# A change to a kernel

A Trainium2 kernel in raw Bass. Each change is traced through the code before it is run; then its result is given, and at the end why.

## The inputs

From the reference program:

~~~python
kernel_name = 'mk_conv_preact_d4_conv_nchw8_r4_8d78a8'
~~~

The reference program's inputs, by name, type and shape:

~~~text
x: float32 [4, 8, 256, 256]
L0_conv_weight: float32 [8, 8, 3, 3]
L0_conv_bias: float32 [8]
L1_conv_weight: float32 [8, 8, 3, 3]
L1_conv_bias: float32 [8]
L2_conv_w1: float32 [8, 256, 1024]
L2_conv_b1: float32 [8, 1024]
L2_conv_w2: float32 [8, 1024, 256]
L2_conv_b2: float32 [8, 256]
L3_conv_weight: float32 [8, 8, 3, 3]
L3_conv_bias: float32 [8]
~~~

## The kernel

This version passes the check below. Parts that the changes do not touch are left out, as marked.

~~~python
from contextlib import ExitStack
import concourse.bass as bass
from concourse import mybir
ALU = mybir.AluOpType
ACT = mybir.ActivationFunctionType
F32 = mybir.dt.float32
F16 = mybir.dt.float16
U32 = mybir.dt.uint32
ds = bass.ds
P = 128
NB, NC, NH, NW = 4, 8, 256, 256
R = 8
W2 = 2
HALF_P = NC * R
NT = NH // R
NJ = NW // W2
IMG = NT * NJ
CH = 512
NCH = IMG // CH
TC = CH // NJ
NPR = NCH // 2
QUAD = 4
NQ = NCH // QUAD
PITCH = NJ + 2
GROUP = 2 * R * W2
EPS = 1e-5
NE, NF = 8, 1024
LAST = NE - 2
ENDING = ((LAST, 0, LAST), (LAST + 1, 0, LAST + 1), (LAST, 1, LAST + 2), (LAST + 1, 1, LAST + 3))
FT = NF // P
DH = W2
NPAIR = NB // 2
TT = 2 * NT
XS, WS, HS = 64.0, 256.0, 16.0
HK = 48
KH = HK + 1
ABOVE, BELOW, THIRD, DEAL = 0, 1, 2, 3
SIDE, EDGE, CWN = P, P + HALF_P, P + 2 * HALF_P
RING = 5
G_RING = 4
G2_BANK, TR_BANK, STAT_BANK = 4, 6, 5
L3_STAT_BANK = (2, 6)
LAST_OUT = ((4, 5), (1, 2))
# ... lines 44 to 47 left out
HCH = CH // 2
WARM_UP = 8
WARM_TILES = 16
THIRDS_BY_ACT = ((10, 0), (10, 1), (11, 0), (11, 1))
RSTD_STEPS = 3
HALO_HALF = 128
X0_CUTS = (0, 3, 5, 7, 8)
PRODUCTS = ((0, 0), (1, 0), (0, 1))
def pieces(g):
    if g == 0:
        return [(0, 1), (1, 1), (2, 2), (4, 1), (5, 1), (6, 2)]
    return [(0, 2), (2, 2), (4, 1), (5, 1), (6, 2)]
PIECES = [(g, i, n) for g in range(12) for i, n in pieces(g)]
PIECE_OF = {(g, i + k): m for m, (g, i, n) in enumerate(PIECES) for k in range(n)}
FIRST_PIECE = {g: PIECE_OF[g, 0] for g in range(12)}
FULL_BY_DVE, LOW_BY_DVE = PIECE_OF[0, 2], PIECE_OF[0, QUAD]
ORDER = [("c", g, i) for g in range(8) for i in range(NCH)]
# ... lines 65 to 70 left out
X_NEW_AT = {k: n + 1 for n, k in enumerate(ORDER)}
PREPARED = {(6, 0, 1): (0, 1), (6, QUAD, 0): (2, 3), (6, QUAD, 1): (4, 5),
            (7, 0, 0): (6, 7), (7, 0, 1): (8, 9), (7, QUAD, 0): (10, 11),
            (7, QUAD, 1): (14, 15)}
IN_LAST_TILES = (12, 13)
POOL_LOW = (3, 5, 7, 9, 11, 13)
EARLY_SUMS = 6
HI_BY_ACT = (1, 3, 5, 6, 7)
def low_by_dve(m):
    return m - sum(k < m for k in POOL_LOW)
def stat_of_step(g):
    return g if g < 8 else g + 4
def image_of_step(g):
    return g % 4
SLOTS = 3
SLOT = [g % SLOTS for g in range(8)] + [g % SLOTS for g in range(4)]
HAD = [max((f for f in range(g) if SLOT[f] == SLOT[g]), default=None) for g in range(12)]
USES = [SLOT[:g].count(SLOT[g]) for g in range(12)]
def bass_program(nc, x, consts, ones, cw, w1, w2, out):
    ctx = ExitStack()
    def at(name, offset, shape, dt):
        return nc.alloc_sbuf_tensor_at(name, shape, dt, offset=offset)
    def sem(name):
        return nc.alloc_semaphore(name)
    base = (nc.sbuf_base + 31) // 32 * 32
    X_OFF = base
    XY_OFF = X_OFF + NB * IMG * 4
    XN_OFF = XY_OFF + NB * IMG * 4
    XN_SLOT = 2 * NT * PITCH * 2
    HALO_OFF = XN_OFF + 2 * XN_SLOT
    CW_OFF = HALO_OFF + 2 * XN_SLOT
    SCR_OFF = CW_OFF + 3 * 2 * CWN * 2
    C_OFF = SCR_OFF + 2 * 2 * CH * 4
    X = at("X", X_OFF, [P, NB * IMG], F32)
    XT = at("XT", XY_OFF, [P, NPAIR, TT, DH, NC, 2, R], F16)
    YT = at("YT", XY_OFF, [P, NPAIR, TT, DH, NC, R], F32)
    XN = [at(f"XN{s}", XN_OFF + s * XN_SLOT, [P, 2, NT, PITCH], F16) for s in range(2)]
    HALO = [at(f"HALO{s}", HALO_OFF + s * XN_SLOT, [P, 2, NT, PITCH], F16) for s in range(2)]
    THIRD_OFF = XY_OFF + 3 * IMG * 4 - 2 * XN_SLOT
    XN.append(at("XN2", THIRD_OFF, [P, 2, NT, PITCH], F16))
    HALO.append(at("HALO2", THIRD_OFF + XN_SLOT, [P, 2, NT, PITCH], F16))
    HID = [at(f"HID{p}", XN_OFF + p * XN_SLOT, [P, 2, FT, CH], F16) for p in range(NPAIR)]
    W1F = at("W1F", HALO_OFF, [P, DH * NF], F32)
    W1S = at("W1S", HALO_OFF + DH * NF * 4, [P, 2, DH * NF], F16)
    W2F = at("W2F", HALO_OFF + XN_SLOT, [P, FT * NW], F32)
    W2S = at("W2S", HALO_OFF + XN_SLOT + FT * NW * 4, [P, 2, FT * NW], F16)
    PRE = at("PRE", XY_OFF + 3 * IMG * 4, [P, NCH, CH], F32)
    PRE3 = at("PRE3", XN_OFF + XN_SLOT, [P, NCH, CH], F32)
    CWF = at("CWF", XY_OFF, [P, 3, CWN], F32)
    CWT = at("CWT", CW_OFF, [P, 2, 3, CWN], F16)
    SCR = at("SCR", SCR_OFF, [P, 2, 2 * CH], F32)
    o = C_OFF
    CONST = at("CONST", o, [P, 2 * P + (FT + DH) * NE], F32); o += (2 * P + (FT + DH) * NE) * 4
    ST = at("ST", o, [P, 4, NCH, 6], F32); o += 4 * NCH * 6 * 4
    MV = at("MV", o, [P, 16, 2], F32); o += 16 * 2 * 4
    SM = at("SM", o, [P, 16, 5], F32); o += 16 * 5 * 4
    SC = at("SC", o, [P, 16, 2], F32); o += 16 * 2 * 4
    RS = at("RS", o, [P, 8], F32); o += 32
    assert o <= nc.sbuf_usable_end, (o, nc.sbuf_usable_end)
    IDF, GRP, BT = CONST[:, 0:P], CONST[:, P:2 * P], CONST[:, 2 * P:]
    HALF = RS[:, 2:3]
    PS = nc.alloc_psum_tensor("PS", [P, 8 * CH], F32)
    def bank(k, p0=0, p1=P):
        if isinstance(k, int):
            return PS[p0:p1, k * CH:(k + 1) * CH]
        return PS[p0:p1, ds(k * CH, CH)]
    def conv_bank(q):
        return q % RING if q < 8 * NCH else L3_BANKS[q - 8 * NCH]
    def stat_psum(n, col):
        k = 0 if n == 13 else L3_STAT_BANK[n - 14] if n > 13 else STAT_BANK
        return PS[:, k * CH + col:k * CH + col + 1]
    def pre(m):
        return PRE[:, m % NCH] if m < 3 * NCH else PRE3[:, m % NCH]
    def xt_part(m, part):
        b, j = m // NCH, m % NCH
        tt = (b % 2) * NT + j * TC
        return XT[:, b // 2, tt:tt + TC, :, :, part, :].rearrange("p t h c r -> p (t h c) r")
    def tr_bank(m):
        return bank(TR_BANK + m % 2).rearrange("p (k r) -> p k r", r=R)
    def yt_part(e, p, dh):
        if isinstance(e, int):
            return YT[:, p, :, dh, e, :]
        return YT[:, p, :, dh, ds(e, 1), :].rearrange("p t e r -> p t (e r)")
    def x_chunk(b, i, n=1):
        return X[:, b * IMG + i * CH:b * IMG + (i + n) * CH]
# ... lines 156 to 185 left out
    pre_mm = sem("pre_mm")
    xt_hi = sem("xt_hi")
    xt_lo = sem("xt_lo")
    xt_whole, xt_lo_pool = sem("xt_whole"), sem("xt_lo_pool")
    w1_hi, w1_ok = sem("w1_hi"), sem("w1_ok")
    w1_first = sem("w1_first")
# ... lines 192 to 199 left out
    def shifted_rows(queue, s, rows, src_rows, by, t0, nt, shift, signal):
        run = (nt - 1) * PITCH + NJ
        src = XN[s][src_rows].rearrange("p k t j -> p k (t j)")
        n = src.shape[0]
        dst = HALO[s][rows:rows + DEAL * (n - 1) + 1:DEAL].rearrange("p k t j -> p k (t j)")
        f = (t0 + by) * PITCH + 1 + shift
        queue.dma_start(dst[:, :, t0 * PITCH:t0 * PITCH + run], src[:, :, f:f + run]
                        ).then_inc(signal, 16)
    def neighbours(t0, t1):
        return ((0, R - 1, -1, max(t0, 1), t1), (1, 0, 1, t0, min(t1, NT - 1)))
    def halo_columns(queue, s, t0, t1, signal, which=(0, 1)):
        for below, row, by, u0, u1 in [neighbours(t0, t1)[k] for k in which]:
            for half in range(2):
                shifted_rows(queue, s, half * HALF_P + (BELOW if below else ABOVE),
                             slice(row, P, R), by, u0, u1 - u0, 0, signal)
    def halo_thirds(queue, s, t0, t1, signal, which=(0, 1)):
        for below, row, by, u0, u1 in [neighbours(t0, t1)[k] for k in which]:
            for half in range(2):
                w = 1 - half
                shifted_rows(queue, s, half * HALF_P + THIRD + DEAL * NC * below,
                             slice(w * HALF_P + row, (w + 1) * HALF_P, R),
                             by, u0, u1 - u0, -1 if w == 1 else 1, signal)
    block = ctx.enter_context(nc.Block())
    @block.sync
    def _(sp):
        def load_image(b, t0, t1, signal):
            sp.dma_start(X[:, b * IMG + t0 * NJ:b * IMG + t1 * NJ], x[b][:, t0 * NJ:t1 * NJ]
                         ).then_inc(signal, 16)
# ... lines 228 to 251 left out
        def load_ones(s):
            rows = HALO[s][HK:HK + HALF_P + 1:HALF_P, 0].rearrange("p t j -> p (t j)")
            sp.wait_ge(zero_ok[s], 4)
            sp.dma_start(rows, ones).then_inc(ones_in[s], 16)
        def load_w1(e):
            if e > 0:
                sp.wait_ge(w1_ok, e)
            sp.dma_start(W1F[:], w1[e if e < NE else e - 2]).then_inc(w1_in, 16)
        def load_w2(e):
            if e > 0:
                sp.wait_ge(w2_ok, e)
            sp.dma_start(W2F[:], w2[e if e < NE else e - 2]).then_inc(w2_in, 16)
# ... lines 264 to 286 left out
        def store(b, i, n=2):
            sp.wait_ge(x_new, X_NEW_AT["c", 8 + b, i + n - 1])
            sp.dma_start(out[b][:, i * CH:(i + n) * CH], x_chunk(b, i, n)).then_inc(out_done, 16)
        def store_half(b, i):
            store(b, i)
            store(b, i + 2)
# ... lines 293 to 302 left out
        halos(11)
        store(NB - 1, 0)
        store(NB - 1, 4, 1)
        store(NB - 1, 6, 1)
        sp.wait_ge(out_done, 16 * (NPR * NB + 2))
    @block.gpsimd
    def _(pool):
        def zero_halo(s, nth):
            for k, p0 in enumerate((0, HALF_P)):
                pool.memset(HALO[s][p0:p0 + HK, :, 0:NT:NT - 1], 0.0).then_inc(zero_ok[s], 1)
                pool.wait_ge(zero_ok[s], 2 * nth + k + 1)
        def zero_pads(s, nth):
            pool.memset(XN[s][:, :, :, 0:PITCH:PITCH - 1], 0.0).then_inc(pads_ok[s], 1)
            pool.wait_ge(pads_ok[s], nth + 1)
        def scale_and_bias(n):
            pool.wait_ge(var_ok, 2 * (n + 1))
            r0, t = RS[:, 0:1], RS[:, 1:2]
            pool.tensor_tensor(r0, SM[:, n, 2:3], HALF, ALU.pow).then_inc(rstd_ok, 1)
            pool.wait_ge(rstd_ok, RSTD_STEPS * n + 1)
            pool.tensor_scalar(t, r0, r0, SM[:, n, 4:5], ALU.mult, ALU.mult).then_inc(rstd_ok, 1)
            pool.wait_ge(rstd_ok, RSTD_STEPS * n + 2)
            pool.tensor_scalar(SC[:, n, 0:1], t, 1.5 * XS, r0, ALU.add, ALU.mult
                               ).then_inc(rstd_ok, 1)
            pool.wait_ge(rstd_ok, RSTD_STEPS * n + 3)
            pool.tensor_tensor(SC[:, n, 1:2], SM[:, n, 3:4], SC[:, n, 0:1], ALU.mult
                               ).then_inc(norm_ok, 1)
# ... lines 329 to 343 left out
        def low_parts(g, first=0, last=None):
            for k in range(len(pieces(g)))[first:last]:
                if FIRST_PIECE[g] + k != LOW_BY_DVE:
                    low_part(FIRST_PIECE[g] + k)
        def pre_chunk(m):
            b, j = m // NCH, m % NCH
            if NCH <= m < 3 * NCH:
                pool.wait_ge(pre_mm, m - NCH + 1)
            if m == 3 * NCH:
                pool.wait_ge(conv_mm, 2 * NCH * 8)
            pool.wait_ge(norm_ok, 8 + b + 1)
            pool.tensor_scalar(pre(m), x_chunk(b, j), SC[:, 8 + b, 0:1], SC[:, 8 + b, 1:2],
                               ALU.mult, ALU.add).then_inc(pre_ok, 1)
# ... lines 357 to 381 left out
        low_parts(7, 3)
        def xt_low(m):
            k = POOL_LOW.index(m)
            pool.wait_ge(xt_whole, k + 1)
            pool.wait_ge(xt_hi, m + 1)
            pool.tensor_tensor(xt_part(m, 1), SCR[:, k % 2, 0:CH], xt_part(m, 0), ALU.subtract
                               ).then_inc(xt_lo_pool, 1)
        for j in range(2, NCH):
            pre_chunk(j)
        scale_and_bias(9)
        for j in range(0, NCH, 2):
            xt_low(3 + j)
            pre_chunk(NCH + j)
            pre_chunk(NCH + j + 1)
        scale_and_bias(10)
        xt_low(11)
        xt_low(13)
        for j in range(NCH):
            pre_chunk(2 * NCH + j)
# ... lines 401 to 424 left out
    def _(act):
# ... lines 426 to 446 left out
            act.activation(SCR[:, m % 2, 0:n * CH], src, ACT.Identity,
                           bias=SC[:, k, 1:2], scale=SC[:, k, 0:1]
                           ).then_inc(xn_ok, 2 if m == FULL_BY_DVE + 1 else 1)
        def slot_free(g):
            act.wait_ge(norm_ok, stat_of_step(g) + 1)
            if HAD[g] is not None:
                s, f = SLOT[g], HAD[g]
                act.wait_ge(conv_mm, 2 * NCH * (f + 1))
                act.wait_ge(halo_a[s], HALO_HALF * USES[g])
                act.wait_ge(halo_b[s], HALO_HALF * USES[g])
            if g == 8:
                act.wait_ge(hid_ok, NE * NPAIR * FT)
            if g == 8:
                act.wait_ge(g2_mm, 4 * (NE - 1) + 2)
            if g == 9:
                act.wait_ge(g2_mm, 4 * NE + 2)
            if g == 10:
                act.wait_ge(ty_mm, 3 * NCH)
        def normalise(g):
            slot_free(g)
            for k in range(len(pieces(g))):
                normalise_piece(FIRST_PIECE[g] + k)
        def xt_high(m):
            act.wait_ge(pre_mm, m + 1)
            act.copy(xt_part(m, 0), tr_bank(m)).then_inc(xt_hi, 1)
            if m in POOL_LOW:
                k = POOL_LOW.index(m)
                if k == 0:
                    act.wait_ge(lo_ok, FIRST_PIECE[8])
                elif k >= 2:
                    act.wait_ge(xt_lo_pool, k - 1)
                act.copy(SCR[:, k % 2, 0:CH], bank(TR_BANK + m % 2)).then_inc(xt_whole, 1)
        def split_high(src, dst, landed, made, e):
            act.wait_ge(landed, 16 * e + 16)
            act.activation(dst[:, 0], src[:], ACT.Copy, scale=WS).then_inc(made, 1)
        def gelu(e, ft, a):
            act.wait_ge(g1_mm, a + 1)
            act.activation(SCR[:, ft % 2, 0:CH], bank(ft % G_RING), ACT.Gelu,
                           bias=BT[:, ds(e * FT + ft, 1)], scale=1.0 / (XS * WS)
                           ).then_inc(gelu_ok, 1)
        def first_hidden():
            for ft in range(FT):
                if ft == 0:
                    act.wait_ge(xt_lo_pool, len(POOL_LOW))
                elif ft >= 2:
                    act.wait_ge(hid_ok, ft - 1)
                gelu(0, ft, ft)
                if ft in HI_BY_ACT:
                    act.wait_ge(gelu_ok, ft + 1)
                    act.activation(HID[0][:, 0, ft], SCR[:, ft % 2, 0:CH], ACT.Copy, scale=HS
                                   ).then_inc(first_hi, 1)
                if ft == 1:
                    split_high(W2F, W2S, w2_in, w2_hi, 0)
        def hidden(e, p):
            for ft in range(FT):
                act.wait_ge(hid_ok, e * 16 + p * FT + (ft - 1))
                gelu(e, ft, e * 16 + p * FT + ft)
        def next_w1(e):
            act.wait_ge(g1_mm, e * 16)
            split_high(W1F, W1S, w1_in, w1_hi, e)
        def result(e, p, dh):
            act.wait_ge(g2_mm, e * 4 + (p * DH + dh + 1))
            act.activation(
                yt_part(e, p, dh),
                bank(G2_BANK + dh).rearrange("p (t r) -> p t r", r=R),
                ACT.Identity, bias=BT[:, ds(e * DH + (NE * FT + dh), 1)],
                scale=1.0 / (HS * WS)).then_inc(yt_ok, 1)
        def results(e):
            for p in range(NPAIR):
                for dh in range(DH):
                    result(e, p, dh)
        act.wait_ge(cw_in, 16)
        act.activation(CWT[:, 0], CWF[:], ACT.Copy, scale=WS).then_inc(cw_hi, 1)
        act.activation(SCR[:, 1, 0:3 * CWN], CWF[:].rearrange("p l k -> p (l k)"), ACT.Copy,
                       scale=WS).then_inc(cw_whole, 1)
        act.wait_ge(cst_in, 16)
        slot_free(0)
        for k in range(6):
            normalise_piece(k)
        for g in range(1, 8):
            normalise(g)
        for m in range(2 * NCH):
            xt_high(m)
            if m == NCH + 1:
                split_high(W1F, W1S, w1_in, w1_hi, 0)
        first_hidden()
        for m in range(2 * NCH, NB * NCH):
            xt_high(m)
            if m == 3 * NCH:
                result(0, 0, 0)
        result(0, 0, 1)
        hidden(0, 1)
        next_w1(1)
        result(0, 1, 0)
        result(0, 1, 1)
        def expert(e):
            act.wait_ge(g2_mm, e * 4)
            split_high(W2F, W2S, w2_in, w2_hi, e)
            with act.Fori(0, NPAIR) as p:
                hidden(e, p)
        with act.Fori(1, LAST) as e:
            expert(e)
            next_w1(e + 1)
            results(e)
        def ending_hidden(k):
            e, p, load = ENDING[k]
            act.wait_ge(g2_mm, 4 * LAST + 2 * k)
            split_high(W2F, W2S, w2_in, w2_hi, load)
            for ft in range(FT):
                a = 16 * LAST + FT * k + ft
                act.wait_ge(hid_ok, a - 1)
                gelu(e, ft, a)
                if p == 1:
                    act.wait_ge(gelu_ok, a + 1)
                    act.activation(HID[k % 2][:, 0, ft], SCR[:, ft % 2, 0:CH], ACT.Copy, scale=HS
                                   ).then_inc(hid_hi, 1)
            if k + 1 < len(ENDING):
                act.wait_ge(g1_mm, 16 * LAST + FT * (k + 1))
                split_high(W1F, W1S, w1_in, w1_hi, load + 1)
        def ending_result(k, dh):
            e, p, _ = ENDING[k]
            act.wait_ge(g2_mm, 4 * LAST + 2 * k + dh + 1)
            act.activation(
                yt_part(e, p, dh),
                bank(G2_BANK + dh).rearrange("p (t r) -> p t r", r=R),
                ACT.Identity, bias=BT[:, e * DH + NE * FT + dh:e * DH + NE * FT + dh + 1],
                scale=1.0 / (HS * WS)).then_inc(yt_ok, 1)
        def last_result(im, dh):
            e, p, _ = ENDING[3]
            act.wait_ge(g2_mm, 4 * NE - 2 + 2 * im + dh + 1)
            act.activation(
                YT[:, p, im * NT:(im + 1) * NT, dh, e, :],
                bank(LAST_OUT[im][dh])[:, 0:HCH].rearrange(
                    "p (t r) -> p t r", r=R),
                ACT.Identity, bias=BT[:, e * DH + NE * FT + dh:e * DH + NE * FT + dh + 1],
                scale=1.0 / (HS * WS)).then_inc(yt_ok, 1)
        for k in range(len(ENDING) - 1):
            ending_hidden(k)
            for dh in range(DH):
                ending_result(k, dh)
        ending_hidden(3)
# ... lines 588 to 592 left out
        for k in range(2, 5):
            normalise_piece(FIRST_PIECE[8] + k)
        for dh in range(DH):
            last_result(1, dh)
        def store(b, i, n=2):
            act.wait_ge(x_new, X_NEW_AT["c", 8 + b, i + n - 1])
            act.dma_start(out[b][:, i * CH:(i + n) * CH], x_chunk(b, i, n)
                          ).then_inc(out_done, 16)
        def last_thirds(g, half):
            s = SLOT[g]
            act.wait_ge(pads_ok[s], 2)
            act.wait_ge(zero_ok[s], 4)
            act.wait_ge(conv_mm, 2 * NCH * (HAD[g] + 1))
            act.wait_ge(lo_ok, PIECE_OF[g, NCH - 1 if half else QUAD] + 1)
            halo_thirds(act, s, half * NT // 2, (half + 1) * NT // 2, (halo_a, halo_b)[half][s])
# ... lines 608 to 613 left out
        store(2, 6)
        store(NB - 1, 2)
        store(NB - 1, 5, 1)
        store(NB - 1, 7, 1)
    @block.vector
    def _(dve):
        bn_count = [0]
        def stats_chunk(n, src, slot):
            dve.bn_stats(ST[:, n % 4, slot], src).then_inc(bn_ok, 1)
            bn_count[0] += 1
        def aggregate(n):
            dve.wait_ge(bn_ok, bn_count[0])
            dve.bn_aggr(MV[:, n], ST[:, n % 4].rearrange("p c s -> p (c s)")
                        ).then_inc(mv_ok, 1)
        def deviation(n):
            dve.wait_ge(mean_mm, n + 1)
            mean = stat_psum(n, 0)
            dve.tensor_tensor(SM[:, n, 0:1], MV[:, n, 0:1], mean, ALU.subtract
                              ).then_inc(dev_ok, 1)
            dve.tensor_scalar(SM[:, n, 3:4], mean, -1.0, None, ALU.mult).then_inc(dev_ok, 1)
            dve.wait_ge(dev_ok, 2 * n + 2)
            dve.scalar_tensor_tensor(out=SM[:, n, 1:2], in0=SM[:, n, 0:1],
                                     scalar=SM[:, n, 0:1], in1=MV[:, n, 1:2],
                                     op0=ALU.mult, op1=ALU.add).then_inc(spread_ok, 1)
        def variance(n):
            dve.wait_ge(var_mm, n + 1)
            dve.tensor_scalar(SM[:, n, 2:3], stat_psum(n, 1), EPS, None, ALU.add
                              ).then_inc(var_ok, 1)
            dve.tensor_scalar(SM[:, n, 4:5], stat_psum(n, 1), EPS, -0.5 * XS, ALU.add, ALU.mult
                              ).then_inc(var_ok, 1)
        def input_stats(b, i):
            if b == 0:
                if i in X0_CUTS:
                    dve.wait_ge(x0_in[X0_CUTS.index(i)], 16)
            elif b == 1:
                dve.wait_ge(x1_in[i // 4], 16)
            else:
                dve.wait_ge(x2_in if b == 2 else x3_in, 16)
            stats_chunk(b, x_chunk(b, i), i)
        def conv_update(g, i):
            q, xc = NCH * g + i, x_chunk(image_of_step(g), i)
            dve.wait_ge(conv_mm, 4 * (q // 2 + 1))
            dve.scalar_tensor_tensor(out=xc, in0=bank(conv_bank(q)), scalar=1.0 / (XS * WS),
                                     in1=xc, op0=ALU.mult, op1=ALU.add).then_inc(x_new, 1)
        def conv_stats(g, i):
            dve.wait_ge(x_new, X_NEW_AT["c", g, i])
            stats_chunk(4 + g, x_chunk(image_of_step(g), i), i)
        def xt_low(m):
            if m in POOL_LOW:
                return
            dve.wait_ge(xt_hi, m + 1)
            dve.tensor_tensor(xt_part(m, 1), tr_bank(m), xt_part(m, 0), ALU.subtract
                              ).then_inc(xt_lo, 1)
        def mlp_chunk(b, i):
            m = NCH * b + i
            xc = x_chunk(b, i)
            dve.wait_ge(ty_mm, m + 1)
            dve.tensor_tensor(xc, bank(TR_BANK + m % 2), xc, ALU.add).then_inc(x_new, 1)
            dve.wait_ge(x_new, X_NEW_AT["y", b, i])
            stats_chunk(12 + b, xc, i)
        def split_low(src, dst, landed, high, made, e):
            dve.wait_ge(landed, 16 * e + 16)
            dve.wait_ge(high, e + 1)
            dve.scalar_tensor_tensor(out=dst[:, 1], in0=src[:], scalar=WS, in1=dst[:, 0],
                                     op0=ALU.mult, op1=ALU.subtract).then_inc(made, 1)
# ... lines 679 to 681 left out
        deviation(0)
        variance(0)
        for i in range(NCH):
            input_stats(1, i)
        aggregate(1)
        def first_whole():
            g, i, n = PIECES[FULL_BY_DVE]
            dve.wait_ge(norm_ok, 1)
            dve.wait_ge(lo_ok, FULL_BY_DVE - 1)
            dve.tensor_scalar(SCR[:, FULL_BY_DVE % 2, 0:n * CH], x_chunk(0, i, n), SC[:, 0, 0:1],
                              SC[:, 0, 1:2], ALU.mult, ALU.add).then_inc(first_full, 1)
        def first_low():
            g, i, n = PIECES[LOW_BY_DVE]
            rows = slice(i * TC, (i + n) * TC)
            dve.wait_ge(hi_ok, LOW_BY_DVE + 1)
            dve.wait_ge(xn_ok, LOW_BY_DVE + 1)
            dve.tensor_tensor(XN[0][:, 1, rows, 1:NJ + 1],
                              SCR[:, LOW_BY_DVE % 2, 0:n * CH].rearrange("p (t j) -> p t j", j=NJ),
                              XN[0][:, 0, rows, 1:NJ + 1], ALU.subtract).then_inc(first_lo, 1)
        first_whole()
        deviation(1)
        first_low()
        variance(1)
        for i in range(NCH):
            input_stats(2, i)
        aggregate(2)
        for i in range(NCH):
# ... lines 709 to 711 left out
            if i == 4:
                variance(2)
        aggregate(3)
        def updates(g, i, n):
            for k in range(n):
                conv_update(g, i + k)
        def stats(g, i, n):
            for k in range(n):
                conv_stats(g, i + k)
        for g in range(EARLY_SUMS):
            for i in range(0, NCH, QUAD):
                updates(g, i, QUAD)
                if i > 0:
                    variance(3 + g)
                stats(g, i, QUAD)
                if i == 0:
                    deviation(3 + g)
            aggregate(4 + g)
        updates(6, 0, QUAD)
        xt_low(0)
        xt_low(1)
        deviation(9)
        stats(6, 0, 2)
        variance(9)
        stats(6, 2, 2)
        xt_low(2)
        updates(6, QUAD, QUAD)
        xt_low(4)
        stats(6, QUAD, QUAD)
        aggregate(10)
        xt_low(6)
        updates(7, 0, QUAD)
        xt_low(8)
        deviation(10)
        stats(7, 0, 2)
        variance(10)
        def first_w1(half, made):
            cols = slice(half * NF // 2, (half + 1) * NF // 2)
            whole = W1F.rearrange("p (h f) -> p h f", h=DH)[:, :, cols]
            high, low = (W1S[:, k].rearrange("p (h f) -> p h f", h=DH)[:, :, cols]
                         for k in range(2))
            dve.wait_ge(w1_in, 16)
            dve.wait_ge(w1_hi, 1)
            dve.scalar_tensor_tensor(out=low, in0=whole, scalar=WS, in1=high, op0=ALU.mult,
                                     op1=ALU.subtract).then_inc(made, 1)
        first_w1(0, w1_first)
        xt_low(10)
        stats(7, 2, 1)
        xt_low(12)
        updates(7, QUAD, 2)
        xt_low(14)
        xt_low(15)
        updates(7, QUAD + 2, 2)
        first_w1(1, w1_ok)
        stats(7, 3, 1)
        def hidden(e, p, extra=None, first=False):
            if not first:
                dve.wait_ge(g2_mm, e * 4 + (2 * p - 2))
            for ft in range(FT):
                a = e * 16 + (p * FT + ft)
                if first and p == 0 and ft in HI_BY_ACT:
                    dve.wait_ge(first_hi, HI_BY_ACT.index(ft) + 1)
                else:
                    dve.wait_ge(gelu_ok, a + 1)
                    dve.tensor_scalar(HID[p][:, 0, ft], SCR[:, ft % 2, 0:CH], HS, None, ALU.mult
                                      ).then_inc(hid_hi, 1)
                    if first and p == 0:
                        dve.wait_ge(hid_hi, ft + 1 - sum(k < ft for k in HI_BY_ACT))
                    else:
                        dve.wait_ge(hid_hi, a + 1 - len(HI_BY_ACT))
                dve.scalar_tensor_tensor(out=HID[p][:, 1, ft], in0=SCR[:, ft % 2, 0:CH],
                                         scalar=HS, in1=HID[p][:, 0, ft], op0=ALU.mult,
                                         op1=ALU.subtract).then_inc(hid_ok, 1)
                if extra is not None:
                    extra(ft)
        def next_w1(e):
            split_low(W1F, W1S, w1_in, w1_hi, w1_ok, e)
        def w2_parts(e):
            split_low(W2F, W2S, w2_in, w2_hi, w2_ok, e)
        def in_first(ft):
            if ft == 1:
                conv_stats(7, QUAD)
                w2_parts(0)
            if ft in (3, 4, 5):
                conv_stats(7, QUAD + ft - 2)
            if ft == 5:
                aggregate(11)
            if ft >= 5:
                xt_low(2 * NCH + ft - 5)
            if ft == 6:
                deviation(11)
            if ft == 7:
                variance(11)
        hidden(0, 0, in_first, first=True)
        for m in range(2 * NCH + 3, NB * NCH):
            xt_low(m)
        dve.wait_ge(pre_mm, NB * NCH)
        hidden(0, 1, first=True)
        next_w1(1)
        with dve.Fori(1, LAST) as e:
            w2_parts(e)
            for p in range(NPAIR):
                hidden(e, p)
            next_w1(e + 1)
        def ending_hidden(k, extra=None):
            e, p, load = ENDING[k]
            dve.wait_ge(g2_mm, 4 * LAST + 2 * k - 2)
            for ft in range(FT):
                a = 16 * LAST + FT * k + ft
                if p == 0:
                    dve.wait_ge(gelu_ok, a + 1)
                    dve.tensor_scalar(HID[k % 2][:, 0, ft], SCR[:, ft % 2, 0:CH], HS, None,
                                      ALU.mult).then_inc(hid_hi, 1)
                dve.wait_ge(hid_hi, a + 1 - len(HI_BY_ACT))
                dve.scalar_tensor_tensor(out=HID[k % 2][:, 1, ft], in0=SCR[:, ft % 2, 0:CH],
                                         scalar=HS, in1=HID[k % 2][:, 0, ft], op0=ALU.mult,
                                         op1=ALU.subtract).then_inc(hid_ok, 1)
                if extra is not None:
                    extra(ft)
            if k + 1 < len(ENDING):
                next_w1(load + 1)
        def in_third(ft):
            if ft in (4, 7):
                mlp_chunk(0, (4, 7).index(ft))
        def in_fourth(ft):
            if ft == 2:
                mlp_chunk(1, 2)
                variance(12)
            if ft in (4, 6):
                mlp_chunk(1, ft // 2 + 1)
        w2_parts(LAST)
        ending_hidden(0)
        w2_parts(LAST + 1)
        ending_hidden(1)
        w2_parts(LAST + 2)
        ending_hidden(2, in_third)
        for i in range(2, NCH):
            mlp_chunk(0, i)
        aggregate(12)
        mlp_chunk(1, 0)
        mlp_chunk(1, 1)
        deviation(12)
        w2_parts(LAST + 3)
        ending_hidden(3, in_fourth)
        for i in range(5, NCH):
            mlp_chunk(1, i)
        aggregate(13)
        deviation(13)
        mlp_chunk(2, 0)
        variance(13)
        for i in range(1, NCH):
            mlp_chunk(2, i)
        aggregate(14)
        mlp_chunk(3, 0)
        def last_updates(g, i, n):
            for k in range(QUAD):
                conv_update(g, i + k)
                if n is not None and k == 0:
                    deviation(n)
                if n is not None and k == 1:
                    variance(n)
        last_updates(8, 0, 14)
        mlp_chunk(3, 1)
# ... lines 875 to 884 left out
        conv_update(9, 3)
        variance(15)
        last_updates(9, QUAD, None)
        for g in range(10, 12):
# ... lines 889 to 891 left out
    def _(pe):
        def group_mean(n):
            pe.wait_ge(mv_ok, n + 1)
            if n == 12:
                pe.wait_ge(yt_ok, 4 * NE - 2)
            elif n == 13:
                pe.wait_ge(gelu_ok, NE * NPAIR * FT)
            elif n == 14:
                pe.wait_ge(yt_ok, 4 * NE + 2)
            elif n == 15:
                pe.wait_ge(x_new, X_NEW_AT["y", 3, 6])
            elif n >= 1:
                pe.wait_ge(var_ok, 2 * n)
            pe.matmul(stat_psum(n, 0), GRP, MV[:, n, 0:1], start=True, stop=True
                      ).then_inc(mean_mm, 1)
        def group_variance(n):
            pe.wait_ge(spread_ok, n + 1)
            pe.matmul(stat_psum(n, 1), GRP, SM[:, n, 1:2], start=True, stop=True
                      ).then_inc(var_mm, 1)
        def centre(g, i):
# ... lines 912 to 930 left out
            to, rows = bank(conv_bank(q)), slice(i * TC, (i + 1) * TC)
            for n, (part, w) in enumerate(((0, 0), (0, 1), (1, 0))):
                if n == 0:
                    pe.wait_ge(hi_ok, PIECE_OF[g, i] + 1)
                if n == 2 and (g, i) == (0, QUAD):
                    pe.wait_ge(first_lo, 1)
                elif n == 2:
                    pe.wait_ge(lo_ok, PIECE_OF[g, i] + 1)
                pe.matmul(to, CWT[:, w, l, 0:P], XN[s][:, part, rows, 1:NJ + 1],
                          start=(n == 0), stop=False)
        def sides(g, i, part, w, signal=None):
            s, l, k = SLOT[g], g // 4, conv_bank(NCH * g + i)
            rows, last = slice(i * TC, (i + 1) * TC), signal is conv_mm
            odd = pe.matmul(bank(k, HALF_P, P), CWT[0:HALF_P, w, l, SIDE:EDGE],
                            XN[s][0:HALF_P, part, rows, 2:NJ + 2], start=False, stop=last)
            even = pe.matmul(bank(k, 0, HALF_P), CWT[HALF_P:P, w, l, SIDE:EDGE],
                             XN[s][HALF_P:P, part, rows, 0:NJ], start=False, stop=last)
            if signal is not None:
                even.then_inc(signal, 1)
                odd.then_inc(signal, 1)
        def halo(g, i, part, w, signal=None):
            s, l, k = SLOT[g], g // 4, conv_bank(NCH * g + i)
            rows, last = slice(i * TC, (i + 1) * TC), signal is conv_mm
            kh = KH if part == 0 else HK
            even = pe.matmul(bank(k, 0, HALF_P), CWT[0:kh, w, l, EDGE:CWN],
                             HALO[s][0:kh, part, rows, 0:NJ], start=False, stop=last)
            odd = pe.matmul(bank(k, HALF_P, P), CWT[HALF_P:HALF_P + kh, w, l, EDGE:CWN],
                            HALO[s][HALF_P:HALF_P + kh, part, rows, 0:NJ],
                            start=False, stop=last)
            if signal is not None:
                even.then_inc(signal, 1)
                odd.then_inc(signal, 1)
        def tiles(g, i0, between=None):
            arrived = halo_a if i0 == 0 else halo_b
            pe.wait_ge(arrived[SLOT[g]], HALO_HALF * (USES[g] + 1))
            crossed = 2 * (NCH * g + i0)
            for a, b, signal in ((0, 1, cross_mm), (2, 3, cross_mm),
                                 (1, 0, conv_mm), (3, 2, conv_mm)):
                if (a, b) == (1, 0) and between is not None:
                    between()
                if signal is conv_mm:
                    crossed += 4
                    pe.wait_ge(cross_mm, crossed)
                for n, (part, w) in enumerate(PRODUCTS):
                    sides(g, i0 + a, part, w, signal if n == 2 else None)
                    halo(g, i0 + b, part, w, signal if n == 2 else None)
        def before_step(g):
            if g == 0:
                pe.wait_ge(cw_ok, 1)
            pe.wait_ge(pads_ok[SLOT[g]], 1 if g < 8 else 2)
            pe.wait_ge(zero_ok[SLOT[g]], 2 if g < 8 else 4)
            pe.wait_ge(ones_in[SLOT[g]], 16 if g < 8 else 32)
        def pre_transposes(m):
            pe.wait_ge(pre_ok, m + 1)
            if m - 2 in POOL_LOW:
                pe.wait_ge(xt_whole, POOL_LOW.index(m - 2) + 1)
            elif m >= 2:
                pe.wait_ge(xt_lo, low_by_dve(m - 1))
            to = bank(TR_BANK + m % 2)
            for t in range(TC):
                mm = pe.transpose(to[:, t * P:(t + 1) * P],
                                  pre(m)[:, t * NJ:(t + 1) * NJ], IDF)
            mm.then_inc(pre_mm, 1)
        def result_transposes(b, i):
            m = NCH * b + i
            if m < 2:
                pe.wait_ge(xt_lo, low_by_dve(NB * NCH))
                pe.wait_ge(yt_ok, 4 * NE - 4)
            else:
                pe.wait_ge(x_new, X_NEW_AT["y", (m - 2) // NCH, (m - 2) % NCH])
            if b >= 2:
                pe.wait_ge(yt_ok, 4 * NE + 2 * (b - 2))
            to = bank(TR_BANK + m % 2)
            for t in range(TC):
                tt = (b % 2) * NT + i * TC + t
                mm = pe.transpose(to[:, t * NJ:(t + 1) * NJ],
                                  YT[:, b // 2, tt].rearrange("p h c r -> p (h c r)"), IDF)
            mm.then_inc(ty_mm, 1)
        def first_product(ft, h, part, w, start=False, stop=False):
            return pe.matmul(bank(ft % G_RING),
                             W1S[:, w, h * NF + ft * P:h * NF + (ft + 1) * P],
                             XT[:, 0, :, h, 0, part, :], start=start, stop=stop)
        def first_tile(ft):
            if ft == 0:
                pe.wait_ge(w1_first, 1)
                pe.wait_ge(xt_hi, 2 * NCH)
            if ft == FT // 2:
                pe.wait_ge(w1_ok, 1)
            for h in range(DH):
                for w in range(2):
                    first_product(ft, h, 0, w, start=(h == 0 and w == 0))
            if ft == 0:
                return
            if ft == 1:
                pe.wait_ge(xt_lo, low_by_dve(2 * NCH))
                pe.wait_ge(xt_lo_pool, len(POOL_LOW))
            for t in ((0, 1) if ft == 1 else (ft,)):
                for h in range(DH):
                    mm = first_product(t, h, 1, 0, stop=(h == DH - 1))
                mm.then_inc(g1_mm, 1)
        def hidden(e, p, between=None, part_of_end=None):
            for ft in range(FT):
                if part_of_end is None:
                    a, load = e * 16 + (p * FT + ft), e
                else:
                    a, load = 16 * LAST + FT * part_of_end + ft, ENDING[part_of_end][2]
                if isinstance(e, int) and a < G_RING:
                    pe.wait_ge(x_new, X_NEW_AT["c", 7, NCH - G_RING + a])
                else:
                    pe.wait_ge(gelu_ok, a - (G_RING - 1))
                if isinstance(e, int) and e == 0 and p == 0:
                    first_tile(ft)
                    continue
                if ft == 0:
                    pe.wait_ge(w1_ok, load + 1)
                    if isinstance(e, int) and e == 0:
                        pe.wait_ge(xt_lo, low_by_dve(2 * NCH * (p + 1)))
                        pe.wait_ge(xt_lo_pool, len(POOL_LOW))
                n = 0
                for h in range(DH):
                    for part, w in ((0, 0), (1, 0), (0, 1)):
                        if isinstance(e, int):
                            rhs = XT[:, p, :, h, e, part, :]
                        else:
                            rhs = XT[:, p, :, h, ds(e, 1), part, :].rearrange(
                                "p t e r -> p t (e r)")
                        mm = pe.matmul(
                            bank(ft % G_RING),
                            W1S[:, w, h * NF + ft * P:h * NF + (ft + 1) * P],
                            rhs, start=(n == 0), stop=(n == 3 * DH - 1))
                        n += 1
                mm.then_inc(g1_mm, 1)
                if between is not None:
                    between(ft)
        def output(e, p, h, between=None, part_of_end=None):
            k = p * DH + h
            if part_of_end is None:
                done, ready, load, slot = e * 4 + k, e * 16 + p * FT, e, p
            else:
                done, ready = 4 * LAST + 2 * part_of_end + h, 16 * LAST + FT * part_of_end
                load, slot = ENDING[part_of_end][2], part_of_end % 2
            if isinstance(e, int) and 4 * e + k == 0:
                pe.wait_ge(x_new, X_NEW_AT["c", 7, NCH - 1])
            elif isinstance(e, int) and 4 * e + k == 1:
                pe.wait_ge(var_ok, 2 * 12)
            else:
                pe.wait_ge(yt_ok, done - 1)
            for ft in range(FT):
                if h == 0:
                    pe.wait_ge(hid_ok, ready + (ft + 1))
                if ft == 0 and h == 0:
                    pe.wait_ge(w2_ok, load + 1)
                for part, w in ((0, 0), (1, 0), (0, 1)):
                    mm = pe.matmul(bank(G2_BANK + h),
                                   W2S[:, w, ft * NW + h * P:ft * NW + (h + 1) * P],
                                   HID[slot][:, part, ft],
                                   start=(ft == 0 and part == 0 and w == 0),
                                   stop=(ft == FT - 1 and w == 1))
                if between is not None:
                    if ft == FT - 1:
                        mm.then_inc(g2_mm, 1)
                    between(ft)
            if between is None:
                mm.then_inc(g2_mm, 1)
        def last_output(im, h):
            done, ready = 4 * NE - 2 + h, NE * NPAIR * FT - FT
            if im == 0:
                pe.wait_ge(yt_ok, done - 1)
            if im == 0 and h == 1:
                pe.wait_ge(var_ok, 2 * 13)
            if im == 1:
                pe.wait_ge(gelu_ok, NE * NPAIR * FT)
            half = slice(im * HCH, (im + 1) * HCH)
            for ft in range(FT):
                if im == 0 and h == 0:
                    pe.wait_ge(hid_ok, ready + ft + 1)
                if im == 0 and h == 0 and ft == 0:
                    pe.wait_ge(w2_ok, ENDING[3][2] + 1)
                for part, w in PRODUCTS:
                    mm = pe.matmul(bank(LAST_OUT[im][h])[:, 0:HCH],
                                   W2S[:, w, ft * NW + h * P:ft * NW + (h + 1) * P],
                                   HID[1][:, part, ft, half],
                                   start=(ft == 0 and part == 0 and w == 0),
                                   stop=(ft == FT - 1 and w == 1))
                if ft == FT - 1:
                    mm.then_inc(g2_mm, 1)
                in_last_output(im, h, ft)
        def expert(e):
            for p in range(NPAIR):
                hidden(e, p)
            for p in range(NPAIR):
                for h in range(DH):
                    output(e, p, h)
        pe.wait_ge(cst_in, 16)
        group_mean(0)
        group_variance(0)
        for _ in range(WARM_UP):
            pe.matmul(PS[:, 0:P], GRP, IDF, start=True, stop=True)
        def keep_warm(n):
            for _ in range(n):
                pe.matmul(bank(TR_BANK), CWT[:, 0, 0, 0:P], XN[0][:, 0, 0:TC, 1:NJ + 1],
                          start=True, stop=True)
        def in_last_tiles():
            for m in IN_LAST_TILES:
                pre_transposes(m)
        before_step(0)
        centre(0, 0)
        keep_warm(2)
        centre(0, 1)
        keep_warm(3)
        group_mean(1)
        keep_warm(4)
        group_variance(1)
        keep_warm(2)
        centre(0, 2)
        centre(0, 3)
        centre(0, 4)
        keep_warm(WARM_TILES)
        group_mean(2)
        keep_warm(WARM_TILES // 4)
        group_variance(2)
        tiles(0, 0)
        for i in range(QUAD + 1, NCH):
            centre(0, i)
        group_mean(3)
        tiles(0, QUAD)
        group_variance(3)
        for g in range(1, 8):
            before_step(g)
            for i in range(0, NCH, QUAD):
                for k in range(QUAD):
                    centre(g, i + k)
                    if i > 0 and k == 2 and g >= EARLY_SUMS:
                        group_variance(3 + g)
                if i > 0 and g < EARLY_SUMS:
                    group_mean(3 + g)
                for m in PREPARED.get((g, i, 0), ()):
                    pre_transposes(m)
                tiles(g, i, in_last_tiles if (g, i) == (7, QUAD) else None)
                if i > 0 and g < EARLY_SUMS:
                    group_variance(3 + g)
                if i == 0 and g >= EARLY_SUMS:
                    group_mean(3 + g)
                for m in PREPARED.get((g, i, 1), ()):
                    pre_transposes(m)
        TRANSPOSED_AT = (0, 1, 3, 4, 5, 6, 7, 8, 9, 10, 11, 12, 13, 14, 15, 15)
        def in_first_output(ft):
            place = h * FT + ft
            if place == 2:
                group_mean(11)
            if place == 5:
                group_variance(11)
            for k, at_place in enumerate(TRANSPOSED_AT):
                if at_place == place:
                    pre_transposes(2 * NCH + k)
        hidden(0, 0)
        for h in range(DH):
            output(0, 0, h, in_first_output)
        hidden(0, 1)
        for h in range(DH):
            output(0, 1, h)
        with pe.Fori(1, LAST) as e:
            expert(e)
        def in_third_hidden(ft):
            if ft in (4, 7):
                result_transposes(0, (4, 7).index(ft))
        def in_third_output(ft):
            places = (1, 3, 7, 9, 11, 13, 14, 15)
            if h * FT + ft in places:
                m = 2 + places.index(h * FT + ft)
                result_transposes(m // NCH, m % NCH)
        def in_fourth_hidden(ft):
            if ft == 0:
                group_mean(12)
            if ft in (2, 4, 6):
                result_transposes(1, 1 + ft // 2)
            if ft == 2:
                group_variance(12)
        def in_last_output(im, h, ft):
            at_place = (im, h, ft)
            if (im, h) == (0, 0) and ft in (1, 3, 5):
                result_transposes(1, 5 + ft // 2)
            if at_place == (1, 0, 2):
                group_mean(13)
            if at_place == (1, 0, 7):
                group_variance(13)
            if at_place in LAST_PLACES:
                result_transposes(2, LAST_PLACES.index(at_place))
        LAST_PLACES = ((1, 0, 5), (1, 0, 7), (1, 1, 2), (1, 1, 6))
        between = ((None, None), (None, None), (in_third_hidden, in_third_output))
        for k, (e, p, _) in enumerate(ENDING[:3]):
            hidden(e, p, between[k][0], k)
            for h in range(DH):
                output(e, p, h, between[k][1], k)
        hidden(NE - 1, 1, in_fourth_hidden, 3)
        for im in range(2):
            for h in range(DH):
                last_output(im, h)
        def results(b, first, last):
            for i in range(first, last + 1):
                result_transposes(b, i)
        def last_centres(g, first, last):
            for i in range(first, last + 1):
                centre(g, i)
        results(2, 4, 5)
        before_step(8)
        last_centres(8, 0, 1)
        results(2, 6, 6)
# ... lines 1239 to 1265 left out
CONVS = ("L0", "L1", "L3")
# ... lines 1267 to 1293 left out
def kernel(**inputs):
    import concourse.bacc as bacc
    import numpy as np
    from concourse.bass_utils import run_bass_kernel_spmd
    nc = bacc.Bacc("TRN2", target_bir_lowering=False, num_devices=1)
    given = {name: np.asarray(a) for name, a in inputs.items()}
    arrays = {}
    tiled = given["x"].reshape(NB, NC, NT, R, NJ, W2)
    arrays["x"] = tiled.transpose(0, 5, 1, 3, 2, 4).reshape(NB, P, IMG)
    same = np.arange(P) % HALF_P // (2 * R)
    group = np.where(same[:, None] == same[None, :], np.float32(1.0 / GROUP), np.float32(0.0))
    b1 = given["L2_conv_b1"].reshape(NE * FT, P).transpose(1, 0)
    b2 = given["L2_conv_b2"].reshape(NE, NJ, DH).transpose(1, 0, 2).reshape(P, NE * DH)
    arrays["consts"] = np.concatenate([np.eye(P, dtype=np.float32), group, b1, b2], 1)
    arrays["conv_bands"] = conv_bands(np, [given[f"{l}_conv_weight"] for l in CONVS],
                                      [given[f"{l}_conv_bias"] for l in CONVS])
    arrays["ones"] = np.full((W2, NT * PITCH), XS, np.float16)
    arrays["w1"] = given["L2_conv_w1"].reshape(NE, P, DH * NF)
    w2 = given["L2_conv_w2"].reshape(NE, FT, P, NJ, DH)
    arrays["w2"] = w2.transpose(0, 2, 1, 4, 3).reshape(NE, P, FT * NW)
    arrays = {name: np.ascontiguousarray(a) for name, a in arrays.items()}
    t = {name: nc.dram_tensor(name, a.shape, F16 if name == "ones" else F32,
                              kind="ExternalInput").ap() for name, a in arrays.items()}
    out = nc.dram_tensor("out", (NB, P, IMG), F32, kind="ExternalOutput").ap()
    bass_program(nc, t["x"], t["consts"], t["ones"], t["conv_bands"], t["w1"], t["w2"], out)
    y = np.asarray(run_bass_kernel_spmd(nc, [arrays], core_ids=[0]).results[0]["out"])
    y = y.reshape(NB, W2, NC, R, NT, NJ).transpose(0, 2, 4, 3, 5, 1)
    return np.ascontiguousarray(y.reshape(NB, NC, NH, NW))
~~~

## The check

Each version is built for the chip and then run in the instruction-level simulator with its race detector on. The run must end, and the outputs must be finite and agree with the reference within bounds. A version can fail by a data race, a semaphore race, a deadlock, NaN or inf, wrong values, a read of memory that it has not written, or a refusal by the build. The simulator fills memory that was never written with NaN and refuses most reads of bytes that still belong to an earlier tile.

## Change 1, to the kernel above

~~~diff
--- before.py
+++ after.py
@@ -497,6 +497,8 @@
                                    ).then_inc(first_hi, 1)
                 if ft == 1:
                     split_high(W2F, W2S, w2_in, w2_hi, 0)
+                if ft >= FT - 2:
+                    xt_high(2 * NCH + ft - (FT - 2))
         def hidden(e, p):
             for ft in range(FT):
                 act.wait_ge(hid_ok, e * 16 + p * FT + (ft - 1))
@@ -530,7 +532,7 @@
             if m == NCH + 1:
                 split_high(W1F, W1S, w1_in, w1_hi, 0)
         first_hidden()
-        for m in range(2 * NCH, NB * NCH):
+        for m in range(2 * NCH + 2, NB * NCH):
             xt_high(m)
             if m == 3 * NCH:
                 result(0, 0, 0)
@@ -800,10 +802,10 @@
                 xt_low(2 * NCH + ft - 5)
             if ft == 6:
                 deviation(11)
-            if ft == 7:
-                variance(11)
         hidden(0, 0, in_first, first=True)
-        for m in range(2 * NCH + 3, NB * NCH):
+        xt_low(2 * NCH + 3)
+        variance(11)
+        for m in range(2 * NCH + 4, NB * NCH):
             xt_low(m)
         dve.wait_ge(pre_mm, NB * NCH)
         hidden(0, 1, first=True)
@@ -1006,27 +1008,27 @@
                 mm = pe.transpose(to[:, t * NJ:(t + 1) * NJ],
                                   YT[:, b // 2, tt].rearrange("p h c r -> p (h c r)"), IDF)
             mm.then_inc(ty_mm, 1)
-        def first_product(ft, h, part, w, start=False, stop=False):
+        def first_product(p, ft, h, part, w, start=False, stop=False):
             return pe.matmul(bank(ft % G_RING),
                              W1S[:, w, h * NF + ft * P:h * NF + (ft + 1) * P],
-                             XT[:, 0, :, h, 0, part, :], start=start, stop=stop)
-        def first_tile(ft):
+                             XT[:, p, :, h, 0, part, :], start=start, stop=stop)
+        def first_tile(p, ft):
             if ft == 0:
                 pe.wait_ge(w1_first, 1)
-                pe.wait_ge(xt_hi, 2 * NCH)
+                pe.wait_ge(xt_hi, 2 * NCH * (p + 1))
             if ft == FT // 2:
                 pe.wait_ge(w1_ok, 1)
             for h in range(DH):
                 for w in range(2):
-                    first_product(ft, h, 0, w, start=(h == 0 and w == 0))
+                    first_product(p, ft, h, 0, w, start=(h == 0 and w == 0))
             if ft == 0:
                 return
             if ft == 1:
-                pe.wait_ge(xt_lo, low_by_dve(2 * NCH))
+                pe.wait_ge(xt_lo, low_by_dve(2 * NCH * (p + 1)))
                 pe.wait_ge(xt_lo_pool, len(POOL_LOW))
             for t in ((0, 1) if ft == 1 else (ft,)):
                 for h in range(DH):
-                    mm = first_product(t, h, 1, 0, stop=(h == DH - 1))
+                    mm = first_product(p, t, h, 1, 0, stop=(h == DH - 1))
                 mm.then_inc(g1_mm, 1)
         def hidden(e, p, between=None, part_of_end=None):
             for ft in range(FT):
@@ -1038,14 +1040,11 @@
                     pe.wait_ge(x_new, X_NEW_AT["c", 7, NCH - G_RING + a])
                 else:
                     pe.wait_ge(gelu_ok, a - (G_RING - 1))
-                if isinstance(e, int) and e == 0 and p == 0:
-                    first_tile(ft)
+                if isinstance(e, int) and e == 0:
+                    first_tile(p, ft)
                     continue
                 if ft == 0:
                     pe.wait_ge(w1_ok, load + 1)
-                    if isinstance(e, int) and e == 0:
-                        pe.wait_ge(xt_lo, low_by_dve(2 * NCH * (p + 1)))
-                        pe.wait_ge(xt_lo_pool, len(POOL_LOW))
                 n = 0
                 for h in range(DH):
                     for part, w in ((0, 0), (1, 0), (0, 1)):
@@ -1173,16 +1172,13 @@
                     group_mean(3 + g)
                 for m in PREPARED.get((g, i, 1), ()):
                     pre_transposes(m)
-        TRANSPOSED_AT = (0, 1, 3, 4, 5, 6, 7, 8, 9, 10, 11, 12, 13, 14, 15, 15)
         def in_first_output(ft):
             place = h * FT + ft
-            if place == 2:
+            pre_transposes(2 * NCH + place)
+            if place == 3:
                 group_mean(11)
             if place == 5:
                 group_variance(11)
-            for k, at_place in enumerate(TRANSPOSED_AT):
-                if at_place == place:
-                    pre_transposes(2 * NCH + k)
         hidden(0, 0)
         for h in range(DH):
             output(0, 0, h, in_first_output)
~~~

### Trace

1. The hunks in diff order.
- ACT `first_hidden`: adds `xt_high(16)` after ft=6 and `xt_high(17)` after ft=7. Touches `pre_mm`, `xt_hi`, banks 6 and 7, and XT pair 1.
- ACT main: the loop now starts at 18.
- DVE: `variance(11)` leaves `in_first`. After `hidden(0,0)` come `xt_low(19)`, `variance(11)` and then `xt_low(20..31)`.
- PE `first_product`/`first_tile`: take p. The waits become `xt_hi` 16(p+1) and `low_by_dve(16(p+1))`.
- PE `hidden`: e=0, p=1 now goes through `first_tile`, and its own `w1_ok`, `xt_lo` and `xt_lo_pool` waits go.
- PE `in_first_output`: transpose 16+place runs first at each place, `group_mean(11)` moves from place 2 to 3, and `group_variance(11)` stays at 5 but now follows the transpose.

2. Coverage of chunks. ACT does 16 and 17 inside `first_hidden`, then 18..31, with `result(0,0,0)` still at m=24. DVE does 16, 17 and 18 at ft=5, 6 and 7, then 19, then 20..31. PE places 0..15 give transposes 16..31. Each chunk occurs once and in order, so `m` still matches the counts of `pre_mm`, `xt_hi` and `xt_lo`. `low_by_dve(m)` for m≥14 is m−6.

3. Can ACT block at ft=6? It has done gelu 6 and the `first_hi` copy (fourth increment), and then waits `pre_mm` 17. PE must finish `hidden(0,0)`: ft=7 waits `gelu_ok` 4, ft=4 waits `w1_ok` 1 (DVE `first_w1(1, w1_ok)`, before its hidden), and ft=1 needs the low parts of 0..15. PE place 0 then waits `hid_ok` 1 and `w2_ok` 1. `w2_ok` comes from DVE at ft=1, fed by ACT `split_high` at ft=1. Transpose 16 waits `xt_lo` low_by_dve(15)=9, which is `xt_low(14)`, already done. It also waits `pre_ok` 17, whose `pre_chunk(16)` asks `pre_mm` 9 and `norm_ok` 11, the latter from `scale_and_bias(10)` on `var_ok` 22. None of these depends on gelu 7. ACT passes.

4. DVE at ft=5: `hid_ok` is 6, then `aggregate(11)`, then `xt_low(16)` waits `xt_hi` 17. ACT reaches `xt_high(16)` after `wait_ge(hid_ok, 5)` for gelu 6, which is met. DVE gives `xt_lo` 11. At ft=6 DVE waits `first_hi` 4, met before `xt_high(16)`. Then `xt_low(17)` waits `xt_hi` 18. ACT at ft=7 waits `hid_ok` 6, runs gelu 7 and the fifth copy, and waits `pre_mm` 18. PE place 1 waits `hid_ok` 2 and `xt_lo` 10, both met. `xt_lo` becomes 12.

5. Is the moved mean reachable? DVE now sits in `deviation(11)` waiting `mean_mm` 12. PE place 2: `hid_ok` 3, transpose 18 needs `xt_lo` 11, met. Place 3: `hid_ok` 4, transpose 19 needs `xt_lo` 12, met because `xt_low(17)` stands ahead of `deviation(11)` in `in_first(6)`. `group_mean(11)` then needs `mv_ok` 12 (aggregate at ft=5) and `var_ok` 22 (`variance(10)`). The mean runs and DVE gives `spread_ok` 12. This interlock is tight, and it holds with exactly the available count.

6. Is the variance reachable? DVE ft=7: `first_hi` 5, `hid_ok` 8, `xt_low(18)` waits `xt_hi` 19. ACT has left `first_hidden` and does `xt_high(18)` on `pre_mm` 19, from place 2. `xt_lo` is 13. `xt_low(19)` waits `xt_hi` 20, fed by transpose 19 at place 3. `xt_lo` is 14. PE place 4: transpose 20 needs 13. Place 5: `hid_ok` 6, transpose 21 needs low_by_dve(20)=14. That is exactly `xt_low(19)`, which the diff places before `variance(11)`. `group_variance(11)` follows on `spread_ok` 12, so `var_mm` 12 releases DVE and `var_ok` reaches 24. With `variance(11)` left at ft=7 this would have been a cycle; the move avoids it.

7. Later places. Place 6: `hid_ok` 7, transpose 22 needs `xt_lo` 15, i.e. `xt_low(20)`, fed by transpose 20. Place 7: `mm.then_inc(g2_mm, 1)` precedes `between`. `output(0,0,1)` waits `var_ok` 24, met. Place 8: transpose 24 needs `pre_ok` 25, hence `norm_ok` 12 from `scale_and_bias(11)` on `var_ok` 24. Part of Pool's code there is left out, so its exact position is not printed; `var_ok` 24 is available before place 8 and Pool's wait for it no longer depends on later PE work. ACT `result(0,0,0)` after `xt_high(24)` finds `g2_mm` 1. Place 15 gives `g2_mm` 2 and then transpose 31 gives `pre_mm` 32.

8. Banks 6 and 7. From m=16 on, transpose m overwrites the bank of m−2 only after `xt_low(m-2)`, which itself followed `xt_high(m-2)` through `xt_hi`. For m=17, `xt_lo` 10 is `xt_low(15)`. While ACT reads bank 7 for 17, DVE may read bank 6 for 16. These are different banks, so no two engines meet in one bank.

9. Bank 5. The mean is written at place 3 and the variance at place 5; `output(0,0,0)` uses bank 4. DVE reads the mean twice before `spread_ok` through `dev_ok` 2n+2. `output(0,0,1)` into bank 5 waits for both `var_ok` increments. The Trainium skill's PSUM page says that a starting matmul clears the written bits of its whole bank but not data. The statistics are single start-and-stop matmuls, so no open group in bank 5 loses a sum.

10. `hidden(0,1)` through `first_tile(1, ft)`. ft=0: a=8, waits `gelu_ok` 5, so gelu 4 has left bank 0. It then waits `xt_hi` 32 and issues four part-0 products with start on the first. The next trip, a=9, waits `gelu_ok` 6 and fills bank 1. It then waits `xt_lo` 26 and `xt_lo_pool` 6, and completes banks 0 and 1 with `g1_mm` 9 and 10. Does opening bank 1 clear bank 0's bits? No, the zero region is one bank. ft=4: a=12, `gelu_ok` 9 needs gelu a=8 on `g1_mm` 9, already sent. ft=7 gives `g1_mm` 16, what `next_w1(1)` awaits before W1S is overwritten. The products (hi,hi), (hi,w-low), (low,hi) over both h are the same set as before.

11. Removed waits. `w1_ok` ≥1 was already met by the same PE queue at p=0, ft=4, and `w1_ok` 1 covers the second half. The removed `xt_lo` wait reappears at ft=1, before any part-1 read. Part-0 reads are newly covered by `xt_hi` 32, whose increments are all from ACT. The p index keeps operands in SBUF with unchanged shapes.

12. Memory overlaps. YT shares XT's bytes: `result(0,0,*)` writes pair 0 only after `g2_mm` 1, after PE's pair-0 reads, and the XT writes in flight are pair 1. Does early `xt_high(16)` hit PRE? Image 2 lies at XT bytes 32768..49151, and PRE starts at 49152. That range overlaps XN2/HALO2, last read by step 5, and PE transpose 16 stands after all conv tiles in program order. Image 3 covers PRE's bytes, but `xt_high(24)` waits `pre_mm` 25, so all 24 chunks there have been read. HID[1] overlaps PRE3; `dve.wait_ge(pre_mm, NB * NCH)` stays before `hidden(0,1)`.

13. SCR. Chunks 16 and 17 are not in `POOL_LOW`, so the moved `xt_high` calls write no SCR half. gelu outputs 6 and 7 remain intact for DVE, and ACT `hidden(0,1)` ft=0 still waits `hid_ok` 7 before overwriting half 0.

14. Weighing. No cycle, unordered pair or changed value was found. The riskiest point is the new interlock of transposes 19 and 21 with the statistics of image 3; `xt_low(2 * NCH + 3)` placed ahead of `variance(11)` closes it. The riskiest new access is the early part-0 read of XT pair 1, closed by `pe.wait_ge(xt_hi, 2 * NCH * (p + 1))`. The unseen Pool lines leave a small doubt. The forecast is that the version passes.

Verdict before the run: it passes the check (chance of passing: 93 in 100).

### Result

The version passed the check.

## Why change 1 passed

A near version deadlocked:

~~~text
DeadlockException: Deadlock detected!
simulate(): machine quiescent with 51 timeline(s) still parked — deadlock:
  core 0 I-1100: parked on SemWait { wait: SyncWait { sync_type: semaphore, id: 150, ant_name: Some("pre_mm"), wait_mode: sem_ge_imm, wait_value: Some(23), wait_reg: None }, receive_overhead_ns: 8 }
  core 0 I-2128: parked on SemWait { wait: SyncWait { sync_type: semaphore, id: 137, ant_name: Some("var_mm"), wait_mode: sem_ge_imm, wait_value: Some(12), wait_reg: None }, receive_overhead_ns: 7 }
[cut]
~~~

From that version to this one:

~~~diff
--- before.py
+++ after.py
@@ -1178,5 +1178,5 @@
             if place == 3:
                 group_mean(11)
-            if place == 6:
+            if place == 5:
                 group_variance(11)
         hidden(0, 0)
~~~

The place where it could most easily have broken is the interlock between the transposes and the statistics of image 3.

On DVE, `variance(11)` stands after `xt_low(2 * NCH + 3)`, that is `xt_low(19)`, and before `xt_low(20)`. While DVE waits for `var_mm` 12, `xt_lo` therefore stays at 20 − 6 = 14. On PE, `pre_transposes(m)` for m from 16 on waits for `xt_lo` ≥ m − 7. Transpose 21 needs 14, which is there; transpose 22 needs 15, which only `xt_low(20)` gives.

So `group_variance(11)` must be issued after transpose 21 at the latest. The line `if place == 5:` does exactly that, since `pre_transposes(2 * NCH + place)` runs first at each place.

The near version had `if place == 6:`. PE then met transpose 22 first and waited for `xt_lo` 15, behind a DVE that waited for the variance matmul. Its message shows both ends: `pre_mm` 23, which is `xt_high(22)` on ACT, and `var_mm` 12, which is `variance(11)`. The printed part does not show the PE wait; it follows from the code.

The mean holds likewise: transpose 19 needs 12, and `xt_low(17)` gives it before `deviation(11)`.

The rule comes from the code's counts and the in-order wait lines; the message confirms it.

On a chip. No chip run of this version is shown, and a pass in the simulator leaves that open.

The trace in hindsight. The forecast was right. Step 6 decided it: with `xt_lo` at 14, transpose 21 can run and `group_variance(11)` follows it; step 5 did the same for the mean with 12. Step 7 gives the next need, 15 from `xt_low(20)`, but does not say that this makes place 5 the last workable one. The near version's run shows that. Step 12 has one wrong detail: by the printed offsets XN2 ends at byte 32512 of the XT area, so image 2's bytes from 32768 on overlap HALO2 only. Step 7 rested partly on Pool lines left out around `scale_and_bias(11)`, and step 12 on reads in `centre`, partly left out. The pass settles both doubts for the simulator. Step 6's claim that `variance(11)` left at ft=7 would close a cycle agrees with the counts (`xt_lo` 13 against 14), but was not run.

To carry over. When a transpose that waits on a consumer's count is moved ahead of a matmul which that consumer also waits for, compute the count at the point where the consumer stops and compare it with the need of every transpose issued before the matmul.
